# A change to a kernel

A Trainium2 kernel in raw Bass. Each change is traced through the code before it is run; then its result is given, and at the end why.

## The inputs

From the reference program:

~~~python
kernel_name = 'mk_adj_preln_d1_adj_r2_568cc6'
_drawn_inputs = setup_inputs
def setup_inputs(seed: int=0):
    np.random.seed(seed)
    _w = jnp.asarray
    def _rec_inputs():
        import jax
        import jax.numpy as jnp
        _gk = jax.random.key(seed)
        x = 7.22e-05 + 1 * jax.random.normal(jax.random.fold_in(_gk, 1), (4096, 256), jnp.float32)
        _a = jax.random.bernoulli(jax.random.fold_in(_gk, 2), 0.000488281, (4096, 4096))
        _a = jnp.logical_or(_a, jnp.eye(4096, dtype=bool))
        _af = _a.astype(jnp.float32)
        _af = _af * jax.random.uniform(jax.random.fold_in(_gk, 3), (4096, 4096), jnp.float32, 0.05, 1)
        adj = _af
        return (x, adj)
    x, adj = _rec_inputs()
    def _L0_gnn_setup():
        import jax, jax.numpy as jnp
        import numpy as np
        N = 8192
        F_IN = 256
        F_OUT = 256
        key = jax.random.key(seed)
        k = jax.random.split(key, 6)
        h = jax.random.normal(k[0], (N, F_IN), dtype=jnp.float32)
        adj = jax.random.uniform(k[1], (N, N), dtype=jnp.float32)
        W_neigh = jax.random.normal(k[2], (F_OUT, F_IN), dtype=jnp.float32) * (1.0 / np.sqrt(F_IN))
        b_neigh = jax.random.normal(k[3], (F_OUT,), dtype=jnp.float32) * 0.01
        W_self = jax.random.normal(k[4], (F_OUT, F_IN), dtype=jnp.float32) * (1.0 / np.sqrt(F_IN))
        b_self = jax.random.normal(k[5], (F_OUT,), dtype=jnp.float32) * 0.01
        return {'h': h, 'adj': adj, 'W_neigh': W_neigh, 'b_neigh': b_neigh, 'W_self': W_self, 'b_self': b_self}
    _L0_gnn_all = _L0_gnn_setup()
    _L0_gnn_in = {k: v for k, v in _L0_gnn_all.items() if k in ('W_neigh', 'b_neigh', 'W_self', 'b_self')}
    del _L0_gnn_all
    return {'x': x, 'adj': adj, 'L0_gnn_W_neigh': _L0_gnn_in['W_neigh'], 'L0_gnn_b_neigh': _L0_gnn_in['b_neigh'], 'L0_gnn_W_self': _L0_gnn_in['W_self'], 'L0_gnn_b_self': _L0_gnn_in['b_self']}
def setup_inputs(seed=0):
    import zlib
    import numpy as np
    out = dict(_drawn_inputs(seed))
    spreads = {}
    factors = {'L0_gnn_b_neigh': 8.0, 'L0_gnn_b_self': 8.0}
    for name, (base, spread) in spreads.items():
        noise = np.random.default_rng([zlib.crc32(name.encode()), seed]).standard_normal(out[name].shape)
        drawn = base * np.exp(spread * noise) if base else spread * noise
        out[name] = jnp.asarray(drawn.astype(out[name].dtype))
    for name, factor in factors.items():
        out[name] = (out[name] * factor).astype(out[name].dtype)
    return out
~~~

## The kernel

This version passes the check below.

~~~python
from contextlib import ExitStack
import concourse.bass as bass
from concourse import mybir
P = 128
ALU = mybir.AluOpType
ACT = mybir.ActivationFunctionType
AX = mybir.AxisListType
F32 = mybir.dt.float32
F32R = mybir.dt.float32r
LN_EPS = 1e-5
DEG_EPS = 1e-5
RING = 4
UJ = 2
UI = 4
def gnn_layer(nc, x, adj, wn, ws, bn, bs, out):
    _, T, F = x.shape
    Q, U, _, _, _ = adj.shape
    KC = F // P
    R = UI * P
    S = Q * U
    assert U * UJ == T and Q * UI == T and F == 2 * P and Q % 2 == 0 and Q == 8 and U == 16
    order = [(s % 2, s // 2) for s in range(2 * U)] + [(s // U, s % U) for s in range(2 * U, S)]
    last_unit = [max(s for s in range(S) if order[s][0] == q) for q in range(Q)]
    groups = [(0, 2), (2, 4)] + [(t, t + 4) for t in range(4, T, 4)]
    group_of_pair = [next(g for g, (a, b) in enumerate(groups) if a <= 2 * p < b) for p in range(T // 2)]
    turn_at = [32, 39, 46] + [16 * q + 8 for q in range(3, Q)]
    weigh_at = [36, 43, 52] + [16 * (q + 1) + 2 for q in range(3, Q)]
    with ExitStack() as ctx:
        def sb(name, shape, dt=F32):
            return ctx.enter_context(nc.sbuf_tensor(name, shape, dt))
        def sem(name):
            return ctx.enter_context(nc.semaphore(name))
        x_sb = sb("x_sb", [P, T, F])
        h_hi = sb("h_hi", [P, T, F], F32R)
        h_lo = sb("h_lo", [P, T, F], F32R)
        adj_raw = sb("adj_raw", [P, RING, UJ, R])
        adj_hi = sb("adj_hi", [P, RING, UJ, R], F32R)
        adj_lo = sb("adj_lo", [P, RING, UJ, R], F32R)
        h_row = sb("h_row", [P, 2, 2, F])
        w_raw = sb("w_raw", [P, KC, 2, F])
        w_hi = sb("w_hi", [P, KC, 2, F], F32R)
        w_lo = sb("w_lo", [P, KC, 2, F], F32R)
        p_hi = sb("p_hi", [P, KC, R], F32R)
        p_lo = sb("p_lo", [P, KC, R], F32R)
        ht_hi = sb("ht_hi", [P, KC, R], F32R)
        ht_lo = sb("ht_lo", [P, KC, R], F32R)
        own = sb("own", [P, UI, F])
        total = sb("total", [P, 2, UJ, R])
        sums = sb("sums", [P, R])
        ones = sb("ones", [P, 1])
        ident = sb("ident", [P, P])
        b_raw = sb("b_raw", [P, 2, F])
        b_sum = sb("b_sum", [P, 1, F])
        stats = sb("stats", [P, T, 6])
        mv = sb("mv", [P, T, 2])
        rstd = sb("rstd", [P, T])
        shift = sb("shift", [P, T])
        consts = sb("consts", [P, 3, 4])
        deg = sb("deg", [P, 2, UI])
        banks = ctx.enter_context(nc.psum_tensor("banks", [P, 8, 512], F32))
        x_parts = [(0, 2), (2, 4), (4, 8), (8, 16), (16, 24), (24, T)]
        s_x = [sem(f"x_loaded{n}") for n in range(len(x_parts))]
        s_w = sem("w_loaded")
        s_b = sem("b_loaded")
        s_raw = [sem(f"adj_raw_loaded{r}") for r in range(RING)]
        s_zero = sem("ident_zeroed")
        s_ident = sem("ident_ready")
        s_ones = sem("ones_ready")
        s_consts = sem("consts_ready")
        s_whi = sem("w_hi_ready")
        s_wlo = sem("w_lo_ready")
        s_bsum = sem("b_sum_ready")
        s_stats = sem("stats_done")
        s_mv = sem("mv_done")
        s_rstd = sem("rstd_step_done")
        s_shift = sem("shift_step_done")
        s_norm = sem("norm_ready")
        s_h = sem("h_pair_ready")
        s_hhi = sem("h_hi_ready")
        s_hlo = sem("h_lo_ready")
        s_hi = sem("adj_hi_ready")
        s_lo = sem("adj_lo_ready")
        s_add = sem("unit_added")
        s_used = sem("adj_unit_used")
        s_half = sem("first_feature_half_complete")
        s_phi = sem("p_hi_ready")
        s_plo = sem("p_lo_ready")
        s_again = sem("h_again_ready")
        s_turned = sem("h_turned")
        s_hthi = sem("ht_hi_ready")
        s_htlo = sem("ht_lo_ready")
        s_own = sem("own_product_done")
        s_owned = sem("own_product_taken")
        s_ownb = sem("own_with_bias")
        s_sums = sem("degree_sums_joined")
        s_summed = sem("degrees_summed")
        s_deg = sem("degree_step_done")
        s_rdeg = sem("rdeg_ready")
        s_weighed = sem("weighed")
        s_joined = sem("rows_joined")
        s_relu = sem("relu_ready")
        s_final = sem("rows_final")
        s_last = sem("last_block_step")
        s_out = sem("out_stored")
        MAIN = [[0, 1], [2, 3]]
        SMALL = [4, 5]
        TURNED = [6, 7]
        SUMMED = 7
        TAIL = [4, 5, 0, 1]
        block = ctx.enter_context(nc.Block())
        @block.sync
        def _(sp):
            def load_x(n):
                a, b = x_parts[n]
                sp.dma_start(x_sb[:, a:b, :], x[:, a:b, :]).then_inc(s_x[n], 16)
            def load_unit(s):
                q, u = order[s]
                if s >= RING:
                    old = s - RING
                    sp.wait_ge(s_hi, old + 1)
                    sp.wait_ge(s_lo, old + 1)
                    sp.wait_ge(s_add, old + 1)
                sp.dma_start(adj_raw[:, s % RING, :, :], adj[q, u, :, :, :]).then_inc(s_raw[s % RING], 16)
            def store_rows(q):
                rows = slice(q * UI, (q + 1) * UI)
                sp.wait_ge(s_final, q + 1)
                sp.dma_start(out[:, rows, :], x_sb[:, rows, :]).then_inc(s_out, 16)
            load_x(0)
            load_unit(0)
            load_unit(1)
            load_x(1)
            load_unit(2)
            load_x(2)
            load_unit(3)
            load_x(3)
            load_unit(4)
            load_unit(5)
            load_x(4)
            load_unit(6)
            load_unit(7)
            load_x(5)
            load_unit(8)
            sp.dma_start(w_raw[:, :, 0, :], wn).then_inc(s_w, 16)
            sp.dma_start(w_raw[:, :, 1, :], ws).then_inc(s_w, 16)
            sp.dma_start(b_raw[:, 0, :], bn.broadcast_to([P, F])).then_inc(s_b, 16)
            sp.dma_start(b_raw[:, 1, :], bs.broadcast_to([P, F])).then_inc(s_b, 16)
            for s in range(9, S):
                load_unit(s)
                for q in range(Q - 1):
                    if s == weigh_at[q] + 12:
                        store_rows(q)
            for b in range(UI):
                row = slice((Q - 1) * UI + b, (Q - 1) * UI + b + 1)
                sp.wait_ge(s_last, 2 * b + 2)
                sp.dma_start(out[:, row, :], x_sb[:, row, :]).then_inc(s_out, 16)
            sp.wait_ge(s_out, 16 * (Q - 1 + UI))
        @block.gpsimd
        def _(pool):
            def norm(g):
                a, b = groups[g]
                cols, n = slice(a, b), b - a
                mean, var = mv[:, cols, 0], mv[:, cols, 1]
                pool.wait_ge(s_mv, g + 1)
                nc.gpsimd.tensor_tensor(rstd[:, cols], var, consts[:, 0, 0:n], ALU.add).then_inc(s_rstd, 1)
                nc.gpsimd.tensor_tensor(shift[:, cols], mean, consts[:, 2, 0:n], ALU.mult).then_inc(s_shift, 1)
                pool.wait_ge(s_rstd, 2 * g + 1)
                nc.gpsimd.tensor_tensor(rstd[:, cols], rstd[:, cols], consts[:, 1, 0:n], ALU.pow).then_inc(s_rstd, 1)
                pool.wait_ge(s_rstd, 2 * g + 2)
                pool.wait_ge(s_shift, g + 1)
                nc.gpsimd.tensor_tensor(shift[:, cols], shift[:, cols], rstd[:, cols], ALU.mult).then_inc(s_norm, 1)
            def add_bias(q):
                pool.wait_ge(s_owned, q + 1)
                if q == 0:
                    pool.wait_ge(s_bsum, 1)
                nc.gpsimd.tensor_tensor(own[:, :, :], own[:, :, :], b_sum[:, :, :].broadcast_to([P, UI, F]), ALU.add) \
                  .then_inc(s_ownb, 1)
            def add_x(q):
                rows = slice(q * UI, (q + 1) * UI)
                pool.wait_ge(s_relu, q + 1)
                nc.gpsimd.tensor_tensor(x_sb[:, rows, :], x_sb[:, rows, :], own[:, :, :], ALU.add).then_inc(s_final, 1)
            nc.gpsimd.memset(ident[:, :], 0.0).then_inc(s_zero, 1)
            for n, value in enumerate((LN_EPS, -0.5, -1.0)):
                nc.gpsimd.memset(consts[:, n, :], value).then_inc(s_consts, 1)
            pool.wait_ge(s_consts, 3)
            norm(0)
            pool.wait_ge(s_zero, 1)
            nc.gpsimd.affine_select(out=ident[:, :], in_=ident[:, :], compare_op=ALU.not_equal, fill=1.0,
                                    base=0, pattern=[[-1, P]], channel_multiplier=1).then_inc(s_ident, 1)
            nc.gpsimd.memset(ones[:, :], 1.0).then_inc(s_ones, 1)
            norm(1)
            for s in range(S):
                if s >= 2 and s <= 26 and (s - 2) % 4 == 0:
                    norm((s - 2) // 4 + 2)
                for q in range(Q):
                    if s == turn_at[q] + 7:
                        add_bias(q)
                    if s == weigh_at[q] + 7:
                        add_x(q)
        @block.scalar
        def _(act):
            def split_unit(s):
                r = s % RING
                act.wait_ge(s_raw[r], 16 * (s // RING + 1))
                if s >= RING:
                    act.wait_ge(s_used, s - RING + 1)
                nc.scalar.activation(adj_hi[:, r, :, :], adj_raw[:, r, :, :], ACT.Copy).then_inc(s_hi, 1)
            def normalise(t, slot):
                return nc.scalar.activation(slot, x_sb[:, t, :], ACT.Relu, bias=shift[:, t:t + 1], scale=rstd[:, t:t + 1])
            def make_h(p):
                act.wait_ge(s_norm, group_of_pair[p] + 1)
                if p >= 2:
                    act.wait_ge(s_hlo, p - 1)
                normalise(2 * p, h_row[:, p % 2, 0, :])
                normalise(2 * p + 1, h_row[:, p % 2, 1, :]).then_inc(s_h, 1)
            def split_h(p):
                act.wait_ge(s_h, p + 1)
                nc.scalar.activation(h_hi[:, 2 * p:2 * p + 2, :], h_row[:, p % 2, :, :], ACT.Copy).then_inc(s_hhi, 1)
            def make_h_again(q):
                if q == 0:
                    act.wait_ge(s_hlo, T // 2)
                else:
                    act.wait_ge(s_turned, 2 * q)
                for t in range(UI):
                    last = normalise(q * UI + t, h_row[:, t // 2, t % 2, :])
                last.then_inc(s_again, 1)
            def turned_high(q):
                if q >= 1:
                    act.wait_ge(s_own, 2 * q)
                for k in range(KC):
                    act.wait_ge(s_turned, 2 * q + k + 1)
                    nc.scalar.activation(ht_hi[:, k, :], banks[:, TURNED[k], :], ACT.Copy).then_inc(s_hthi, 1)
            def take_own(q):
                act.wait_ge(s_own, 2 * q + 2)
                if q >= 1:
                    act.wait_ge(s_final, q)
                nc.scalar.activation(own[:, 0:2, :], banks[:, SMALL[0], :].rearrange("p (t f) -> p t f", t=2), ACT.Copy)
                nc.scalar.activation(own[:, 2:4, :], banks[:, SMALL[1], :].rearrange("p (t f) -> p t f", t=2), ACT.Copy) \
                  .then_inc(s_owned, 1)
            def product_high(q):
                if q >= 1:
                    act.wait_ge(s_weighed, 2 * q)
                for k in range(KC):
                    if k == 0:
                        act.wait_ge(s_half, q + 1)
                    else:
                        act.wait_ge(s_used, last_unit[q] + 1)
                    nc.scalar.activation(p_hi[:, k, :], banks[:, MAIN[q % 2][k], :], ACT.Copy).then_inc(s_phi, 1)
            def relu(q):
                act.wait_ge(s_joined, q + 1)
                nc.scalar.activation(own[:, :, :], own[:, :, :], ACT.Relu).then_inc(s_relu, 1)
            make_h(0)
            split_h(0)
            for s in range(S):
                split_unit(s)
                if s % 2 == 0 and s // 2 + 1 < T // 2:
                    make_h(s // 2 + 1)
                if s % 2 == 1 and s // 2 + 1 < T // 2:
                    split_h(s // 2 + 1)
                if s == 20:
                    act.wait_ge(s_w, 32)
                    nc.scalar.activation(w_hi[:, :, :, :], w_raw[:, :, :, :], ACT.Copy).then_inc(s_whi, 1)
                for q in range(Q):
                    if s == turn_at[q] + 1:
                        make_h_again(q)
                    if s == turn_at[q] + 4:
                        turned_high(q)
                    if s == turn_at[q] + 6:
                        take_own(q)
                    if q != 1 and s == last_unit[q] + 3 or q == 1 and s == weigh_at[0] + 4:
                        product_high(q)
                    if s == weigh_at[q] + 6:
                        relu(q)
            product_high(Q - 1)
        @block.vector
        def _(dve):
            def statistics(g):
                a, b = groups[g]
                for t in range(a, b):
                    last = nc.vector.bn_stats(stats[:, t, :], x_sb[:, t, :])
                last.then_inc(s_stats, 1)
            def means(g):
                a, b = groups[g]
                dve.wait_ge(s_stats, g + 1)
                for t in range(a, b):
                    last = nc.vector.bn_aggr(mv[:, t, :], stats[:, t, :])
                last.then_inc(s_mv, 1)
            def split_h(p):
                dve.wait_ge(s_hhi, p + 1)
                nc.vector.tensor_tensor(h_lo[:, 2 * p:2 * p + 2, :], h_row[:, p % 2, :, :],
                                        h_hi[:, 2 * p:2 * p + 2, :].bitcast(F32), ALU.subtract).then_inc(s_hlo, 1)
            def split_unit(s):
                r = s % RING
                dve.wait_ge(s_hi, s + 1)
                if s >= RING:
                    dve.wait_ge(s_used, s - RING + 1)
                nc.vector.tensor_tensor(adj_lo[:, r, :, :], adj_raw[:, r, :, :], adj_hi[:, r, :, :].bitcast(F32),
                                        ALU.subtract).then_inc(s_lo, 1)
            def add_unit(s):
                q, u = order[s]
                if u == 0:
                    if q >= 2:
                        dve.wait_ge(s_sums, q - 1)
                    nc.vector.tensor_copy(total[:, q % 2, :, :], adj_raw[:, s % RING, :, :]).then_inc(s_add, 1)
                else:
                    dve.wait_ge(s_add, s)
                    nc.vector.tensor_tensor(total[:, q % 2, :, :], total[:, q % 2, :, :], adj_raw[:, s % RING, :, :],
                                            ALU.add).then_inc(s_add, 1)
            def join_sums(q):
                dve.wait_ge(s_add, last_unit[q] + 1)
                if q >= 1:
                    dve.wait_ge(s_summed, q)
                nc.vector.tensor_tensor(sums[:, :], total[:, q % 2, 0, :], total[:, q % 2, 1, :], ALU.add).then_inc(s_sums, 1)
            def turned_low(q):
                for k in range(KC):
                    dve.wait_ge(s_hthi, 2 * q + k + 1)
                    nc.vector.tensor_tensor(ht_lo[:, k, :], banks[:, TURNED[k], :], ht_hi[:, k, :].bitcast(F32),
                                            ALU.subtract).then_inc(s_htlo, 1)
            def product_low(q):
                for k in range(KC):
                    dve.wait_ge(s_phi, 2 * q + k + 1)
                    nc.vector.tensor_tensor(p_lo[:, k, :], banks[:, MAIN[q % 2][k], :], p_hi[:, k, :].bitcast(F32),
                                            ALU.subtract).then_inc(s_plo, 1)
            def degrees(q):
                dve.wait_ge(s_summed, q + 1)
                nc.vector.tensor_scalar(deg[:, 0, :], banks[:, SUMMED, 0:UI], DEG_EPS, None, ALU.add).then_inc(s_deg, 1)
                dve.wait_ge(s_deg, q + 1)
                nc.vector.reciprocal(deg[:, 1, :], deg[:, 0, :]).then_inc(s_rdeg, 1)
            def join_rows(q):
                dve.wait_ge(s_weighed, 2 * q + 2)
                dve.wait_ge(s_ownb, q + 1)
                dve.wait_ge(s_rdeg, q + 1)
                for t in range(UI):
                    last = nc.vector.scalar_tensor_tensor(
                        out=own[:, t, :], in0=banks[:, SMALL[t // 2], (t % 2) * F:(t % 2 + 1) * F],
                        scalar=deg[:, 1, t:t + 1], in1=own[:, t, :], op0=ALU.mult, op1=ALU.add)
                last.then_inc(s_joined, 1)
            dve.wait_ge(s_x[0], 16)
            statistics(0)
            means(0)
            split_h(0)
            split_unit(0)
            add_unit(0)
            dve.wait_ge(s_x[1], 16)
            statistics(1)
            means(1)
            split_unit(1)
            add_unit(1)
            dve.wait_ge(s_x[2], 16)
            statistics(2)
            means(2)
            for s in range(2, S):
                if s % 2 == 0 and s < T:
                    split_h(s // 2)
                split_unit(s)
                add_unit(s)
                if s % 4 == 1 and (s - 1) // 4 + 2 < len(groups):
                    g = (s - 1) // 4 + 2
                    dve.wait_ge(s_x[g // 2 + 1], 16)
                    statistics(g)
                    means(g)
                if s == 21:
                    dve.wait_ge(s_whi, 1)
                    nc.vector.tensor_tensor(w_lo[:, :, :, :], w_raw[:, :, :, :], w_hi[:, :, :, :].bitcast(F32),
                                            ALU.subtract).then_inc(s_wlo, 1)
                    dve.wait_ge(s_b, 32)
                    nc.vector.tensor_tensor(b_sum[:, 0, :], b_raw[:, 0, :], b_raw[:, 1, :], ALU.add).then_inc(s_bsum, 1)
                for q in range(Q):
                    if s == turn_at[q] + 4:
                        turned_low(q)
                    if q != 1 and s == last_unit[q] + 3 or q == 1 and s == weigh_at[0] + 4:
                        product_low(q)
                    if q != 1 and s == last_unit[q] or q == 1 and s == weigh_at[0] + 4:
                        join_sums(q)
                    if s == weigh_at[q] + 3:
                        degrees(q)
                    if s == weigh_at[q] + 5:
                        join_rows(q)
            product_low(Q - 1)
            degrees(Q - 1)
            dve.wait_ge(s_ownb, Q)
            dve.wait_ge(s_rdeg, Q)
            for t in range(UI):
                row = (Q - 1) * UI + t
                dve.wait_ge(s_weighed, 2 * (Q - 1) + t + 1)
                nc.vector.scalar_tensor_tensor(out=own[:, t, :], in0=banks[:, TAIL[t], 0:F], scalar=deg[:, 1, t:t + 1],
                                               in1=own[:, t, :], op0=ALU.mult, op1=ALU.add).then_inc(s_last, 1)
                dve.wait_ge(s_last, 2 * t + 1)
                nc.vector.scalar_tensor_tensor(out=x_sb[:, row, :], in0=own[:, t, :], scalar=0.0, in1=x_sb[:, row, :],
                                               op0=ALU.max, op1=ALU.add).then_inc(s_last, 1)
        @block.tensor
        def _(pe):
            def add_unit(s):
                q, u = order[s]
                r = s % RING
                if s < T and s % 2 == 0:
                    pe.wait_ge(s_hlo, s // 2 + 1)
                if u == 0 and q >= 2:
                    pe.wait_ge(s_plo, 2 * (q - 1))
                pe.wait_ge(s_lo, s + 1)
                for k in range(KC):
                    bank = banks[:, MAIN[q % 2][k], :]
                    feats = slice(k * P, (k + 1) * P)
                    for a in range(UJ):
                        j = UJ * u + a
                        first, last = j == 0, j == T - 1
                        nc.tensor.matmul(bank, h_hi[:, j, feats], adj_hi[:, r, a, :], start=first, stop=False)
                        nc.tensor.matmul(bank, h_lo[:, j, feats], adj_hi[:, r, a, :], start=False, stop=False)
                        done = nc.tensor.matmul(bank, h_hi[:, j, feats], adj_lo[:, r, a, :], start=False, stop=last)
                    if k == 0 and u == U - 1:
                        done.then_inc(s_half, 1)
                done.then_inc(s_used, 1)
            def turn(q):
                pe.wait_ge(s_again, q + 1)
                if q == 0:
                    pe.wait_ge(s_ident, 1)
                else:
                    pe.wait_ge(s_htlo, 2 * q)
                if q >= 1:
                    pe.wait_ge(s_deg, q)
                for k in range(KC):
                    for t in range(UI):
                        last = nc.tensor.transpose(banks[:, TURNED[k], t * P:(t + 1) * P],
                                                   h_row[:, t // 2, t % 2, k * P:(k + 1) * P], ident[:, :])
                    last.then_inc(s_turned, 1)
            def small_product(bank, high, low, which, t):
                cols = slice(t * P, (t + 1) * P)
                terms = [(m, w, k) for k in range(KC) for m, w in ((high, w_hi), (high, w_lo), (low, w_hi))]
                for n, (m, w, k) in enumerate(terms):
                    last = nc.tensor.matmul(bank, m[:, k, cols], w[:, k, which, :], start=(n == 0),
                                            stop=(n == len(terms) - 1))
                return last
            def own_product(q):
                pe.wait_ge(s_htlo, 2 * q + 2)
                if q == 0:
                    pe.wait_ge(s_wlo, 1)
                else:
                    pe.wait_ge(s_joined, q)
                for t in range(UI):
                    last = small_product(banks[:, SMALL[t // 2], (t % 2) * F:(t % 2 + 1) * F], ht_hi, ht_lo, 1, t)
                    if t % 2 == 1:
                        last.then_inc(s_own, 1)
            def sum_degrees(q):
                pe.wait_ge(s_sums, q + 1)
                pe.wait_ge(s_htlo, 2 * q + 2)
                if q == 0:
                    pe.wait_ge(s_ones, 1)
                else:
                    pe.wait_ge(s_deg, q)
                for t in range(UI):
                    last = nc.tensor.matmul(banks[:, SUMMED, t:t + 1], sums[:, t * P:(t + 1) * P], ones[:, :],
                                            start=True, stop=True)
                last.then_inc(s_summed, 1)
            def weigh(q):
                pe.wait_ge(s_plo, 2 * q + 2)
                pe.wait_ge(s_owned, q + 1)
                for t in range(UI):
                    if q == Q - 1:
                        bank = banks[:, TAIL[t], 0:F]
                    else:
                        bank = banks[:, SMALL[t // 2], (t % 2) * F:(t % 2 + 1) * F]
                    last = small_product(bank, p_hi, p_lo, 0, t)
                    if q == Q - 1 or t % 2 == 1:
                        last.then_inc(s_weighed, 1)
            for s in range(S):
                add_unit(s)
                for q in range(Q):
                    if s == turn_at[q]:
                        turn(q)
                    if s == turn_at[q] + 2:
                        own_product(q)
                    if s == weigh_at[q] - 1:
                        sum_degrees(q)
                    if s == weigh_at[q]:
                        weigh(q)
            sum_degrees(Q - 1)
            weigh(Q - 1)
def kernel(x, adj, L0_gnn_W_neigh, L0_gnn_b_neigh, L0_gnn_W_self, L0_gnn_b_self):
    import numpy as np
    import concourse.bacc as bacc
    from concourse.bass_utils import run_bass_kernel_spmd
    x, adj, wn, bn, ws, bs = (np.asarray(a) for a in (
        x, adj, L0_gnn_W_neigh, L0_gnn_b_neigh, L0_gnn_W_self, L0_gnn_b_self))
    N, F = x.shape
    T, Q, U = N // P, N // (UI * P), N // (UJ * P)
    def turned_weights(w):
        return w.T.reshape(F // P, P, F).transpose(1, 0, 2)
    arrays = {
        "x_in": x.reshape(T, P, F).transpose(1, 0, 2),
        "adj_in": adj.reshape(Q, UI * P, U, UJ, P).transpose(0, 2, 4, 3, 1),
        "w_neigh": turned_weights(wn),
        "w_self": turned_weights(ws),
        "b_neigh": bn.reshape(1, F),
        "b_self": bs.reshape(1, F),
    }
    arrays = {name: np.ascontiguousarray(a) for name, a in arrays.items()}
    nc = bacc.Bacc("TRN2", target_bir_lowering=False, num_devices=1)
    args = [nc.dram_tensor(name, a.shape, mybir.dt.from_np(a.dtype), kind="ExternalInput").ap()
            for name, a in arrays.items()]
    args.append(nc.dram_tensor("rows_out", (P, T, F), F32, kind="ExternalOutput").ap())
    gnn_layer(nc, *args)
    result = run_bass_kernel_spmd(nc, [arrays], core_ids=[0])
    rows = result.results[0]["rows_out"]
    return np.ascontiguousarray(rows.transpose(1, 0, 2)).reshape(N, F)
~~~

## The check

Each version is built for the chip and then run in the instruction-level simulator with its race detector on. The run must end, and the outputs must be finite and agree with the reference within bounds. A version can fail by a data race, a semaphore race, a deadlock, NaN or inf, wrong values, a read of memory that it has not written, or a refusal by the build. The simulator fills memory that was never written with NaN and refuses most reads of bytes that still belong to an earlier tile.

## Change 1, to the kernel above

~~~diff
--- before.py
+++ after.py
@@ -12,6 +12,7 @@
 RING = 4
 UJ = 2
 UI = 4
+WARM = 9
 def gnn_layer(nc, x, adj, wn, ws, bn, bs, out):
     _, T, F = x.shape
     Q, U, _, _, _ = adj.shape
@@ -21,8 +22,10 @@
     assert U * UJ == T and Q * UI == T and F == 2 * P and Q % 2 == 0 and Q == 8 and U == 16
     order = [(s % 2, s // 2) for s in range(2 * U)] + [(s // U, s % U) for s in range(2 * U, S)]
     last_unit = [max(s for s in range(S) if order[s][0] == q) for q in range(Q)]
-    groups = [(0, 2), (2, 4)] + [(t, t + 4) for t in range(4, T, 4)]
-    group_of_pair = [next(g for g, (a, b) in enumerate(groups) if a <= 2 * p < b) for p in range(T // 2)]
+    PAIRS = T // 2
+    by_dma = [(q, u) for u in range(U) for q in range(2) if u % 2 != q]
+    by_vector = [order[s] not in by_dma for s in range(S)]
+    vector_added = [sum(by_vector[:s + 1]) for s in range(S)]
     turn_at = [32, 39, 46] + [16 * q + 8 for q in range(3, Q)]
     weigh_at = [36, 43, 52] + [16 * (q + 1) + 2 for q in range(3, Q)]
     with ExitStack() as ctx:
@@ -46,6 +49,7 @@
         ht_lo = sb("ht_lo", [P, KC, R], F32R)
         own = sb("own", [P, UI, F])
         total = sb("total", [P, 2, UJ, R])
+        total_dma = sb("total_dma", [P, 2, UJ, R])
         sums = sb("sums", [P, R])
         ones = sb("ones", [P, 1])
         ident = sb("ident", [P, P])
@@ -55,14 +59,21 @@
         mv = sb("mv", [P, T, 2])
         rstd = sb("rstd", [P, T])
         shift = sb("shift", [P, T])
-        consts = sb("consts", [P, 3, 4])
+        consts = sb("consts", [P, 3, 2])
         deg = sb("deg", [P, 2, UI])
         banks = ctx.enter_context(nc.psum_tensor("banks", [P, 8, 512], F32))
-        x_parts = [(0, 2), (2, 4), (4, 8), (8, 16), (16, 24), (24, T)]
-        s_x = [sem(f"x_loaded{n}") for n in range(len(x_parts))]
+        s_x = [sem(f"x_pair_loaded{n}") for n in range(PAIRS)]
+        s_x1 = sem("x_second_tile_loaded")
         s_w = sem("w_loaded")
         s_b = sem("b_loaded")
         s_raw = [sem(f"adj_raw_loaded{r}") for r in range(RING)]
+        s_raw0 = sem("first_half_unit_loaded")
+        s_warm = sem("warm_zeroed")
+        s_y = sem("first_tiles_scaled")
+        s_hhi0 = sem("first_tiles_h_hi")
+        s_hlo0 = sem("first_tile_h_lo")
+        s_hi0 = sem("first_half_unit_hi")
+        s_lo0 = sem("first_half_unit_lo")
         s_zero = sem("ident_zeroed")
         s_ident = sem("ident_ready")
         s_ones = sem("ones_ready")
@@ -81,6 +92,7 @@
         s_hi = sem("adj_hi_ready")
         s_lo = sem("adj_lo_ready")
         s_add = sem("unit_added")
+        s_dadd = [sem(f"unit_added_by_dma{q}") for q in range(2)]
         s_used = sem("adj_unit_used")
         s_half = sem("first_feature_half_complete")
         s_phi = sem("p_hi_ready")
@@ -92,6 +104,7 @@
         s_own = sem("own_product_done")
         s_owned = sem("own_product_taken")
         s_ownb = sem("own_with_bias")
+        s_both = sem("both_totals_joined")
         s_sums = sem("degree_sums_joined")
         s_summed = sem("degrees_summed")
         s_deg = sem("degree_step_done")
@@ -110,64 +123,82 @@
         block = ctx.enter_context(nc.Block())
         @block.sync
         def _(sp):
-            def load_x(n):
-                a, b = x_parts[n]
-                sp.dma_start(x_sb[:, a:b, :], x[:, a:b, :]).then_inc(s_x[n], 16)
+            def load_x(p):
+                sp.dma_start(x_sb[:, 2 * p:2 * p + 2, :], x[:, 2 * p:2 * p + 2, :]).then_inc(s_x[p], 16)
             def load_unit(s):
                 q, u = order[s]
                 if s >= RING:
                     old = s - RING
                     sp.wait_ge(s_hi, old + 1)
                     sp.wait_ge(s_lo, old + 1)
-                    sp.wait_ge(s_add, old + 1)
+                    if by_vector[old]:
+                        sp.wait_ge(s_add, vector_added[old])
                 sp.dma_start(adj_raw[:, s % RING, :, :], adj[q, u, :, :, :]).then_inc(s_raw[s % RING], 16)
             def store_rows(q):
                 rows = slice(q * UI, (q + 1) * UI)
                 sp.wait_ge(s_final, q + 1)
                 sp.dma_start(out[:, rows, :], x_sb[:, rows, :]).then_inc(s_out, 16)
-            load_x(0)
-            load_unit(0)
+            sp.dma_start(x_sb[:, 0, :], x[:, 0, :]).then_inc(s_x[0], 16)
+            sp.dma_start(adj_raw[:, 0, 0, :], adj[0, 0, :, 0, :]).then_inc(s_raw0, 16)
+            sp.dma_start(x_sb[:, 1, :], x[:, 1, :]).then_inc(s_x1, 16)
+            sp.dma_start(adj_raw[:, 0, 1, :], adj[0, 0, :, 1, :]).then_inc(s_raw[0], 16)
+            load_x(1)
             load_unit(1)
-            load_x(1)
             load_unit(2)
             load_x(2)
             load_unit(3)
             load_x(3)
-            load_unit(4)
-            load_unit(5)
-            load_x(4)
-            load_unit(6)
-            load_unit(7)
-            load_x(5)
-            load_unit(8)
-            sp.dma_start(w_raw[:, :, 0, :], wn).then_inc(s_w, 16)
-            sp.dma_start(w_raw[:, :, 1, :], ws).then_inc(s_w, 16)
-            sp.dma_start(b_raw[:, 0, :], bn.broadcast_to([P, F])).then_inc(s_b, 16)
-            sp.dma_start(b_raw[:, 1, :], bs.broadcast_to([P, F])).then_inc(s_b, 16)
-            for s in range(9, S):
+            for s in range(RING, S):
                 load_unit(s)
+                if s % 2 == 0 and s // 2 + 2 < PAIRS:
+                    load_x(s // 2 + 2)
+                if s == 9:
+                    sp.dma_start(w_raw[:, :, 0, :], wn).then_inc(s_w, 16)
+                if s == 11:
+                    sp.dma_start(w_raw[:, :, 1, :], ws).then_inc(s_w, 16)
+                if s == 13:
+                    sp.dma_start(b_raw[:, 0, :], bn.broadcast_to([P, F])).then_inc(s_b, 16)
+                    sp.dma_start(b_raw[:, 1, :], bs.broadcast_to([P, F])).then_inc(s_b, 16)
                 for q in range(Q - 1):
                     if s == weigh_at[q] + 12:
                         store_rows(q)
             for b in range(UI):
                 row = slice((Q - 1) * UI + b, (Q - 1) * UI + b + 1)
-                sp.wait_ge(s_last, 2 * b + 2)
+                sp.wait_ge(s_last, UI + b + 1)
                 sp.dma_start(out[:, row, :], x_sb[:, row, :]).then_inc(s_out, 16)
             sp.wait_ge(s_out, 16 * (Q - 1 + UI))
         @block.gpsimd
         def _(pool):
-            def norm(g):
-                a, b = groups[g]
-                cols, n = slice(a, b), b - a
+            def norm(g, cols, need):
+                n = cols.stop - cols.start
                 mean, var = mv[:, cols, 0], mv[:, cols, 1]
-                pool.wait_ge(s_mv, g + 1)
+                pool.wait_ge(s_mv, need)
                 nc.gpsimd.tensor_tensor(rstd[:, cols], var, consts[:, 0, 0:n], ALU.add).then_inc(s_rstd, 1)
                 nc.gpsimd.tensor_tensor(shift[:, cols], mean, consts[:, 2, 0:n], ALU.mult).then_inc(s_shift, 1)
                 pool.wait_ge(s_rstd, 2 * g + 1)
                 nc.gpsimd.tensor_tensor(rstd[:, cols], rstd[:, cols], consts[:, 1, 0:n], ALU.pow).then_inc(s_rstd, 1)
                 pool.wait_ge(s_rstd, 2 * g + 2)
-                pool.wait_ge(s_shift, g + 1)
+                pool.wait_ge(s_shift, g)
                 nc.gpsimd.tensor_tensor(shift[:, cols], shift[:, cols], rstd[:, cols], ALU.mult).then_inc(s_norm, 1)
+            def first_norm(t):
+                cols = slice(t, t + 1)
+                pool.wait_ge(s_mv, t + 1)
+                nc.gpsimd.tensor_tensor(rstd[:, cols], mv[:, cols, 1], consts[:, 0, 0:1], ALU.add).then_inc(s_rstd, 1)
+                pool.wait_ge(s_rstd, 2 * t + 1)
+                nc.gpsimd.tensor_tensor(rstd[:, cols], rstd[:, cols], consts[:, 1, 0:1], ALU.pow).then_inc(s_rstd, 1)
+            def first_shift():
+                nc.gpsimd.tensor_tensor(shift[:, 0:2], mv[:, 0:2, 0], consts[:, 2, :], ALU.mult).then_inc(s_shift, 1)
+                pool.wait_ge(s_shift, 1)
+                pool.wait_ge(s_rstd, 4)
+                nc.gpsimd.tensor_tensor(shift[:, 0:2], shift[:, 0:2], rstd[:, 0:2], ALU.mult).then_inc(s_norm, 1)
+            def add_unit(n):
+                q, u = by_dma[n]
+                pool.wait_ge(s_used, 2 * n + 1)
+                if n >= 2:
+                    pool.wait_ge(s_dadd[q], 16 * (n // 2))
+                    pool.dma_start(total_dma[:, q, :, :], adj[q, u, :, :, :], accum_op=ALU.add).then_inc(s_dadd[q], 16)
+                else:
+                    pool.dma_start(total_dma[:, q, :, :], adj[q, u, :, :, :]).then_inc(s_dadd[q], 16)
             def add_bias(q):
                 pool.wait_ge(s_owned, q + 1)
                 if q == 0:
@@ -182,15 +213,20 @@
             for n, value in enumerate((LN_EPS, -0.5, -1.0)):
                 nc.gpsimd.memset(consts[:, n, :], value).then_inc(s_consts, 1)
             pool.wait_ge(s_consts, 3)
-            norm(0)
+            first_norm(0)
+            first_norm(1)
+            first_shift()
             pool.wait_ge(s_zero, 1)
             nc.gpsimd.affine_select(out=ident[:, :], in_=ident[:, :], compare_op=ALU.not_equal, fill=1.0,
                                     base=0, pattern=[[-1, P]], channel_multiplier=1).then_inc(s_ident, 1)
             nc.gpsimd.memset(ones[:, :], 1.0).then_inc(s_ones, 1)
-            norm(1)
+            norm(2, slice(2, 4), 3)
             for s in range(S):
-                if s >= 2 and s <= 26 and (s - 2) % 4 == 0:
-                    norm((s - 2) // 4 + 2)
+                if s % 2 == 0 and s // 2 + 2 < PAIRS:
+                    p = s // 2 + 2
+                    norm(p + 1, slice(2 * p, 2 * p + 2), p + 2)
+                if s % 2 == 1 and s // 2 < len(by_dma):
+                    add_unit(s // 2)
                 for q in range(Q):
                     if s == turn_at[q] + 7:
                         add_bias(q)
@@ -207,13 +243,19 @@
             def normalise(t, slot):
                 return nc.scalar.activation(slot, x_sb[:, t, :], ACT.Relu, bias=shift[:, t:t + 1], scale=rstd[:, t:t + 1])
             def make_h(p):
-                act.wait_ge(s_norm, group_of_pair[p] + 1)
+                act.wait_ge(s_norm, p + 1)
                 if p >= 2:
                     act.wait_ge(s_hlo, p - 1)
                 normalise(2 * p, h_row[:, p % 2, 0, :])
                 normalise(2 * p + 1, h_row[:, p % 2, 1, :]).then_inc(s_h, 1)
+            def first_split(a):
+                act.wait_ge(s_y, a + 1)
+                nc.scalar.activation(h_hi[:, a, :], h_row[:, 0, a, :], ACT.Relu).then_inc(s_hhi0, 1)
+            def first_half_unit(a):
+                act.wait_ge(*((s_raw0, 16) if a == 0 else (s_raw[0], 16)))
+                nc.scalar.activation(adj_hi[:, 0, a, :], adj_raw[:, 0, a, :], ACT.Copy).then_inc(s_hi0 if a == 0 else s_hi, 1)
             def split_h(p):
-                act.wait_ge(s_h, p + 1)
+                act.wait_ge(s_h, p)
                 nc.scalar.activation(h_hi[:, 2 * p:2 * p + 2, :], h_row[:, p % 2, :, :], ACT.Copy).then_inc(s_hhi, 1)
             def make_h_again(q):
                 if q == 0:
@@ -248,9 +290,12 @@
             def relu(q):
                 act.wait_ge(s_joined, q + 1)
                 nc.scalar.activation(own[:, :, :], own[:, :, :], ACT.Relu).then_inc(s_relu, 1)
-            make_h(0)
-            split_h(0)
-            for s in range(S):
+            first_half_unit(0)
+            first_split(0)
+            first_split(1)
+            first_half_unit(1)
+            make_h(1)
+            for s in range(1, S):
                 split_unit(s)
                 if s % 2 == 0 and s // 2 + 1 < T // 2:
                     make_h(s // 2 + 1)
@@ -273,19 +318,32 @@
             product_high(Q - 1)
         @block.vector
         def _(dve):
-            def statistics(g):
-                a, b = groups[g]
-                for t in range(a, b):
+            def statistics(tiles, need):
+                for t in tiles:
                     last = nc.vector.bn_stats(stats[:, t, :], x_sb[:, t, :])
                 last.then_inc(s_stats, 1)
-            def means(g):
-                a, b = groups[g]
-                dve.wait_ge(s_stats, g + 1)
-                for t in range(a, b):
+                dve.wait_ge(s_stats, need)
+                for t in tiles:
                     last = nc.vector.bn_aggr(mv[:, t, :], stats[:, t, :])
                 last.then_inc(s_mv, 1)
+            def pair_statistics(p):
+                dve.wait_ge(s_x[p], 16)
+                statistics((2 * p, 2 * p + 1), p + 2)
+            def first_scaled(t):
+                dve.wait_ge(s_rstd, 2 * t + 2)
+                nc.vector.tensor_scalar(h_row[:, 0, t, :], x_sb[:, t, :], mv[:, t, 0:1], rstd[:, t:t + 1],
+                                        ALU.subtract, ALU.mult).then_inc(s_y, 1)
+            def first_low(t):
+                dve.wait_ge(s_hhi0, t + 1)
+                nc.vector.scalar_tensor_tensor(out=h_lo[:, t, :], in0=h_row[:, 0, t, :], scalar=0.0,
+                                               in1=h_hi[:, t, :].bitcast(F32), op0=ALU.max, op1=ALU.subtract) \
+                  .then_inc(s_hlo0 if t == 0 else s_hlo, 1)
+            def first_half_unit(a):
+                dve.wait_ge(*((s_hi0, 1) if a == 0 else (s_hi, 1)))
+                nc.vector.tensor_tensor(adj_lo[:, 0, a, :], adj_raw[:, 0, a, :], adj_hi[:, 0, a, :].bitcast(F32),
+                                        ALU.subtract).then_inc(s_lo0 if a == 0 else s_lo, 1)
             def split_h(p):
-                dve.wait_ge(s_hhi, p + 1)
+                dve.wait_ge(s_hhi, p)
                 nc.vector.tensor_tensor(h_lo[:, 2 * p:2 * p + 2, :], h_row[:, p % 2, :, :],
                                         h_hi[:, 2 * p:2 * p + 2, :].bitcast(F32), ALU.subtract).then_inc(s_hlo, 1)
             def split_unit(s):
@@ -297,16 +355,21 @@
                                         ALU.subtract).then_inc(s_lo, 1)
             def add_unit(s):
                 q, u = order[s]
-                if u == 0:
+                if u == (0 if q != 1 else 1):
                     if q >= 2:
                         dve.wait_ge(s_sums, q - 1)
                     nc.vector.tensor_copy(total[:, q % 2, :, :], adj_raw[:, s % RING, :, :]).then_inc(s_add, 1)
                 else:
-                    dve.wait_ge(s_add, s)
+                    dve.wait_ge(s_add, vector_added[s] - 1)
                     nc.vector.tensor_tensor(total[:, q % 2, :, :], total[:, q % 2, :, :], adj_raw[:, s % RING, :, :],
                                             ALU.add).then_inc(s_add, 1)
             def join_sums(q):
-                dve.wait_ge(s_add, last_unit[q] + 1)
+                dve.wait_ge(s_add, vector_added[last_unit[q]])
+                if q < 2:
+                    dve.wait_ge(s_dadd[q], 16 * (len(by_dma) // 2))
+                    nc.vector.tensor_tensor(total[:, q, :, :], total[:, q, :, :], total_dma[:, q, :, :], ALU.add) \
+                      .then_inc(s_both, 1)
+                    dve.wait_ge(s_both, q + 1)
                 if q >= 1:
                     dve.wait_ge(s_summed, q)
                 nc.vector.tensor_tensor(sums[:, :], total[:, q % 2, 0, :], total[:, q % 2, 1, :], ALU.add).then_inc(s_sums, 1)
@@ -334,30 +397,29 @@
                         out=own[:, t, :], in0=banks[:, SMALL[t // 2], (t % 2) * F:(t % 2 + 1) * F],
                         scalar=deg[:, 1, t:t + 1], in1=own[:, t, :], op0=ALU.mult, op1=ALU.add)
                 last.then_inc(s_joined, 1)
+            nc.vector.memset(p_hi[:, 0, :].bitcast(F32), 0.0).then_inc(s_warm, 1)
             dve.wait_ge(s_x[0], 16)
-            statistics(0)
-            means(0)
-            split_h(0)
-            split_unit(0)
+            statistics((0,), 1)
+            dve.wait_ge(s_x1, 16)
+            statistics((1,), 2)
+            first_scaled(0)
+            first_scaled(1)
+            first_low(0)
+            first_half_unit(0)
+            first_low(1)
+            first_half_unit(1)
+            pair_statistics(1)
             add_unit(0)
-            dve.wait_ge(s_x[1], 16)
-            statistics(1)
-            means(1)
             split_unit(1)
-            add_unit(1)
-            dve.wait_ge(s_x[2], 16)
-            statistics(2)
-            means(2)
+            pair_statistics(2)
             for s in range(2, S):
                 if s % 2 == 0 and s < T:
                     split_h(s // 2)
                 split_unit(s)
-                add_unit(s)
-                if s % 4 == 1 and (s - 1) // 4 + 2 < len(groups):
-                    g = (s - 1) // 4 + 2
-                    dve.wait_ge(s_x[g // 2 + 1], 16)
-                    statistics(g)
-                    means(g)
+                if s % 2 == 0 and s // 2 + 2 < PAIRS:
+                    pair_statistics(s // 2 + 2)
+                if by_vector[s]:
+                    add_unit(s)
                 if s == 21:
                     dve.wait_ge(s_whi, 1)
                     nc.vector.tensor_tensor(w_lo[:, :, :, :], w_raw[:, :, :, :], w_hi[:, :, :, :].bitcast(F32),
@@ -369,26 +431,41 @@
                         turned_low(q)
                     if q != 1 and s == last_unit[q] + 3 or q == 1 and s == weigh_at[0] + 4:
                         product_low(q)
-                    if q != 1 and s == last_unit[q] or q == 1 and s == weigh_at[0] + 4:
+                    if q >= 2 and s == last_unit[q] or q < 2 and s == weigh_at[q] - 2:
                         join_sums(q)
                     if s == weigh_at[q] + 3:
                         degrees(q)
                     if s == weigh_at[q] + 5:
                         join_rows(q)
+            degrees(Q - 1)
             product_low(Q - 1)
-            degrees(Q - 1)
             dve.wait_ge(s_ownb, Q)
             dve.wait_ge(s_rdeg, Q)
             for t in range(UI):
-                row = (Q - 1) * UI + t
                 dve.wait_ge(s_weighed, 2 * (Q - 1) + t + 1)
                 nc.vector.scalar_tensor_tensor(out=own[:, t, :], in0=banks[:, TAIL[t], 0:F], scalar=deg[:, 1, t:t + 1],
                                                in1=own[:, t, :], op0=ALU.mult, op1=ALU.add).then_inc(s_last, 1)
-                dve.wait_ge(s_last, 2 * t + 1)
+            for t in range(UI):
+                row = (Q - 1) * UI + t
+                dve.wait_ge(s_last, t + 1)
                 nc.vector.scalar_tensor_tensor(out=x_sb[:, row, :], in0=own[:, t, :], scalar=0.0, in1=x_sb[:, row, :],
                                                op0=ALU.max, op1=ALU.add).then_inc(s_last, 1)
         @block.tensor
         def _(pe):
+            def first_unit():
+                for a in range(UJ):
+                    for stage, (m, high) in enumerate(((h_hi, adj_hi), (h_lo, adj_hi), (h_hi, adj_lo))):
+                        if stage == 0:
+                            pe.wait_ge(*((s_hi0, 1) if a == 0 else (s_hi, 1)))
+                            pe.wait_ge(s_hhi0, a + 1)
+                        elif stage == 1:
+                            pe.wait_ge(*((s_hlo0, 1) if a == 0 else (s_hlo, 1)))
+                        else:
+                            pe.wait_ge(*((s_lo0, 1) if a == 0 else (s_lo, 1)))
+                        for k in range(KC):
+                            done = nc.tensor.matmul(banks[:, MAIN[0][k], :], m[:, a, k * P:(k + 1) * P], high[:, 0, a, :],
+                                                    start=(a == 0 and stage == 0), stop=False)
+                done.then_inc(s_used, 1)
             def add_unit(s):
                 q, u = order[s]
                 r = s % RING
@@ -454,14 +531,27 @@
                 pe.wait_ge(s_plo, 2 * q + 2)
                 pe.wait_ge(s_owned, q + 1)
                 for t in range(UI):
-                    if q == Q - 1:
-                        bank = banks[:, TAIL[t], 0:F]
-                    else:
-                        bank = banks[:, SMALL[t // 2], (t % 2) * F:(t % 2 + 1) * F]
-                    last = small_product(bank, p_hi, p_lo, 0, t)
-                    if q == Q - 1 or t % 2 == 1:
+                    last = small_product(banks[:, SMALL[t // 2], (t % 2) * F:(t % 2 + 1) * F], p_hi, p_lo, 0, t)
+                    if t % 2 == 1:
                         last.then_inc(s_weighed, 1)
-            for s in range(S):
+            def weigh_last():
+                pe.wait_ge(s_owned, Q)
+                for k in range(KC):
+                    pe.wait_ge(s_plo, 2 * (Q - 1) + k + 1)
+                    for t in range(UI):
+                        cols = slice(t * P, (t + 1) * P)
+                        for n, (m, w) in enumerate(((p_hi, w_hi), (p_hi, w_lo), (p_lo, w_hi))):
+                            last = nc.tensor.matmul(banks[:, TAIL[t], 0:F], m[:, k, cols], w[:, k, 0, :],
+                                                    start=(k == 0 and n == 0), stop=(k == KC - 1 and n == 2))
+                        if k == KC - 1:
+                            last.then_inc(s_weighed, 1)
+            pe.wait_ge(s_warm, 1)
+            for _ in range(WARM):
+                nc.tensor.matmul(banks[:, SMALL[0], :], p_hi[:, 0, 0:P], p_hi[:, 0, :], start=True, stop=True)
+            first_unit()
+            for s in range(1, S):
+                if s == S - 1:
+                    sum_degrees(Q - 1)
                 add_unit(s)
                 for q in range(Q):
                     if s == turn_at[q]:
@@ -472,8 +562,7 @@
                         sum_degrees(q)
                     if s == weigh_at[q]:
                         weigh(q)
-            sum_degrees(Q - 1)
-            weigh(Q - 1)
+            weigh_last()
 def kernel(x, adj, L0_gnn_W_neigh, L0_gnn_b_neigh, L0_gnn_W_self, L0_gnn_b_self):
     import numpy as np
     import concourse.bacc as bacc
~~~

### Trace

1. Hunks in order.
 - `WARM = 9`. `groups` goes. `by_dma`, `by_vector` and `vector_added` arrive.
 - `total_dma` [P,2,2,512] F32 is added. `consts` shrinks to [P,3,2].
 - Semaphores: `s_x` becomes one per pair. `s_x1`, `s_raw0`, `s_warm`, `s_y`, `s_hhi0`, `s_hlo0`, `s_hi0`, `s_lo0`, `s_dadd[2]` and `s_both` are new.
 - sync: first x pair and first unit loaded in halves, x by pairs, `s_add` waits use `vector_added`, tail waits use `UI + b + 1`.
 - gpsimd: `first_norm`, `first_shift`, `norm(g, cols, need)`, and accumulate DMAs into `total_dma`.
 - scalar: `first_split`, `first_half_unit`; `split_h` waits shift by one.
 - vector: new start, `pair_statistics`, conditional `add_unit`, `join_sums` with a second total and a new place, tail reordered.
 - tensor: warm matmuls into bank 4, `first_unit`, `weigh_last`, and the last `sum_degrees` moved before the final unit.

2. Space in bytes per partition. x, h_hi, h_lo: 98304. adj_raw/hi/lo: 49152. h_row 4096, w 12288, p and ht 16384, own 4096, total 8192, sums 2048. That is 194560. ones 4, ident 512, b_raw 2048, b_sum 1024, stats 768, mv 256, rstd 128, shift 128, consts 24, deg 32 bring 199484. total_dma 8192 gives 207676. The Trainium skill's SBUF page gives about 208 KiB usable, 212992 bytes, so about 5.2 KiB remains before small padding. It fits.

3. Unit partition. `by_dma` is (1,0),(0,1),(1,2),(0,3)...: entry n has u=n, with q=1 for even n. In `order` these are s=1,2,5,6,9,10,... So `by_vector` is true at s=0,3,4,7,8,... and `vector_added` is 1,1,1,2,3,3,3,4. The vector engine's first unit for q=1 is u=1, s=3, and `if u == (0 if q != 1 else 1)` makes it a copy. At s=4, `s_add` ≥ 3-1 = 2. All consistent.

4. Startup on Pool and vector. s_mv: tile 0 gives 1, tile 1 gives 2, pair 1 gives 3, pair p gives p+2; `norm(p + 1, ..., p + 2)` matches. s_rstd: 1,2,3,4, then `norm(2)` waits 5 and 6. s_shift: 1, then `norm(2)` waits 2. s_norm: 1, 2, and `make_h(p)` waits p+1. `first_scaled(t)` waits s_rstd 2 and 4, and Pool had waited `s_mv` before these, so the mv scalar is ordered too. Does anything read `shift[:, 0:2]` unordered? `make_h_again(0)` does, but the scalar engine has by then waited s_norm up to 16. Closed.

5. h pair 0. `first_scaled` writes y to h_row slot 0; `first_split` writes Relu(y) to h_hi; `first_low` writes max(y,0)-h_hi. s_hlo becomes 1 at tile 1. `split_h(p)` waits s_h ≥ p and s_hhi ≥ p, with first p=1: `make_h(1)` gives s_h=1. s_hlo becomes p+1 and the tensor engine's `s // 2 + 1` at s=2 is 2. `make_h(2)` waits s_hlo ≥ 1 before overwriting slot 0; the last read there is `first_low(1)`, whose increment that is, after `first_low(0)` on the same FIFO. Closed.

6. Half units. The scalar engine waits s_raw0, then s_raw[0] ≥ 16; the next load in slot 0 (s=4) lifts it to 32, as `16 * (s // RING + 1)` asks. s_hi and s_lo get one increment each from half 1, so unit numbering is kept. Startup order: scalar unit half 0, split 0, split 1, half 1; vector low 0, half 0, low 1, half 1. No cycle. `first_unit` waits each stage's operand, and starts both MAIN[0] banks only at a=0, stage 0.

7. Warm matmuls. `p_hi[:, 0, :].bitcast(F32)` is zeroed and `s_warm` is awaited. Bank 4 is later restarted by `start=(n == 0)` in `own_product`. Whether the builder objects to a float32r operand zeroed through an F32 view is not settled by any printed line.

8. Accumulate DMA. It is issued from gpsimd, which the Trainium skill's DMA page requires for accumulation. For n=2, q=1 it waits s_dadd[1] ≥ 16; for n=15, q=0 it waits 112. The first touch (n=0,1) is a plain copy, so nothing unwritten is read. `join_sums` waits 16*8=128 per q, matching eight DMAs each.

9. Pool blocking. `add_unit(n)` at s=2n+1 waits s_used ≥ 2n+1, meaning unit 2n, which needs h pair n. The norm of pair n+2 was issued at s=2n, ahead of it. Vector statistics for pair n+2 follow `split_unit(2n)`, and the x load for that pair follows `load_unit(2n)`. n=0, n=7 and n=15 all proceed.

10. Place of `join_sums`. The old line ran it for q=0 at `last_unit[0]` = 30. The new line is `if q >= 2 and s == last_unit[q] or q < 2 and s == weigh_at[q] - 2:`. With `weigh_at` = [36, 43, 52, ...], q=0 moves to s=34 and q=1 to s=41. Who needs the result earlier? `add_unit` on the same engine: `if q >= 2: dve.wait_ge(s_sums, q - 1)`.

11. Run by hand. order[32] = (32 // 16, 32 % 16) = (2, 0). `by_dma` holds only q 0 and 1, so `by_vector[32]` is true. In the s=32 trip, `split_unit(32)` is followed by `add_unit(32)`: u=0 equals `0 if q != 1`, q=2, so vector waits s_sums ≥ 1. The only increment of s_sums is the last instruction of `join_sums`, on vector. `join_sums(0)` stands in the s=34 trip, behind that wait in vector's own stream. At s=30 no call matches now (34 and 41 for q<2; 47 for q=2). s_sums is 0, and the wait can never be met.

12. Spread of the stall. Vector has issued `split_unit(32)`, so s_lo ends at 33. The tensor engine at unit 33 waits s_lo ≥ 34. `load_unit(36)` waits `s_add` for unit 32, which never arrives. Scalar soon stops in `split_unit` on s_used or s_raw. The run cannot end. For q=1 the place would have been fine: s=41 is before `add_unit(48)`, which waits 2.

13. Remaining places. Tail: s_last counts 1..4 for the weighted rows, then 5..8; sync waits `UI + b + 1` = 5..8. `weigh_last` uses separate banks 4, 5, 0, 1 per t, with start only at k=0, n=0. The early `sum_degrees(7)` at s=127 waits s_sums 8 from vector's s=127 trip, which needs only unit 126 used at most (`s_used` ≥ 124), so no further cycle. These are never reached.

14. Weighing. The self-wait at s=32 on vector is certain on every schedule: the wait on s_sums precedes its sole producer in one in-order stream. The float32r zeroing is only an open possibility of a refusal, and no earlier race was found. The forecast is a hang.

Verdict before the run: it deadlocks (chance of passing: 3 in 100).

### Result

The version deadlocked.

~~~text
DeadlockException: Deadlock detected!
simulate(): machine quiescent with 6 timeline(s) still parked — deadlock:
  Core 0: DVE waits for an instruction of its own.
  Core 0: DVE is stuck at I-1715 (TensorCopy, kernel.py:361): degree_sums_joined (Sem162) is 0 and must be >= 1. DVE I-1734 (TensorTensor, kernel.py:375) would add 1, but comes 11 instructions after this wait, on the same engine; 7 more instructions would add to it.
  Core 0: PL is stuck at I-772 (EventSemaphore, just before kernel.py:206): own_product_taken (Sem159) is 0 and must be >= 1. ACT I-1029 (Activation, kernel.py:279) would add 1, but comes 9 instructions after I-1015, where ACT is stuck; 7 more instructions would add to it.
  Core 0: ACT is stuck at I-1015 (EventSemaphore, just before kernel.py:242): adj_raw_loaded0 (Sem119) is 144 and must be >= 160. SP I-193 (DMACopy, kernel.py:136) would add 16, but SP is stuck at it; 22 more instructions would add to it.
  Core 0: PE is stuck at I-2834 (EventSemaphore, just before kernel.py:483): p_lo_ready (Sem153) is 0 and must be >= 2. DVE I-1722 (TensorTensor, kernel.py:384) would add 1, but comes 4 instructions after I-1715, where DVE is stuck; 15 more instructions would add to it.
  Core 0: SP is stuck at I-193 (DMACopy, kernel.py:136): unit_added (Sem147) is 16 and must be >= 17. DVE I-1715 (TensorCopy, kernel.py:361) would add 1, but DVE is stuck at it; 95 more instructions would add to it.
~~~

## Trying a fix

Steps 10 and 11 found this. DVE I-1715, the copy for unit 32, needs degree_sums_joined 1 and reads 0; I-1734, 11 instructions later, belongs to join_sums(0). This repair puts that join before unit 32; s=31 is the last such trip.

~~~diff
--- before.py
+++ after.py
@@ -432,5 +432,5 @@
                     if q != 1 and s == last_unit[q] + 3 or q == 1 and s == weigh_at[0] + 4:
                         product_low(q)
-                    if q >= 2 and s == last_unit[q] or q < 2 and s == weigh_at[q] - 2:
+                    if q != 1 and s == max(last_unit[q], 2 * U - 1) or q == 1 and s == weigh_at[q] - 2:
                         join_sums(q)
                     if s == weigh_at[q] + 3:
~~~

At s=31 join_sums(0) precedes the wait of unit 32. Its new risk is the wait for s_dadd[0] at 128: DMA n=15 needs s_used 31, and unit 30 needs only s_lo 31, already issued, so there is no cycle. q=1 stays at 41 and q>=2 at last_unit. No space is added. What remains is a hidden race, for instance over s_rstd, whose third increment follows the second without a wait, or a fault in the tail never reached before. Chance of passing: 86 in 100.

The patched version passed the check.

The run confirms that `join_sums(0)` at s=31 ends the deadlock; the patched version was not run on a chip. It cures the fault and gives up the later place for q=0: Vector may now wait at s=31 for DMA n=15. "unit 30 needs only s_lo 31" is false: it also waits `s_hlo` ≥ 16, from the s=30 trip. "without a wait" is false: `first_norm(1)` waits on `s_mv`, though not on `s_rstd`.

## Why change 1 failed

Rule, from the code and the message: a wait cannot precede its only producers on one in-order engine. In the passing kernel, the call at `last_unit[0]` = 30 came before unit 32, so the wait that guards the reuse of `total` by q=2 could be met.

The Trainium skill's PSUM page calls the VectorE queue strict FIFO, so a chip would hang too (not run).

The trace in hindsight. Steps 10 and 11 decided it, and both hold.

Step 12 is false in "The tensor engine at unit 33 waits s_lo ≥ 34": the message has PE waiting for `p_lo_ready` ≥ 2, which is `pe.wait_ge(s_plo, 2 * (q - 1))` at unit 32, since `product_low(0)` comes in Vector's s=33 trip.

Step 12's "s_used or s_raw" for Scalar resolves to `s_raw[0]`, 144 against 160.

Step 7's open doubt, the float32r operand zeroed through an F32 view, is settled for this check: the failing version built and ran, and the patched version keeps those lines. The trace named no second fault.

To carry over. When a change moves a call that increments a semaphore to a later loop trip, list every wait on that semaphore in the same engine's stream and check that each still comes after the increment it needs. The reuse of a double buffer can hold such a wait.
